# Re-ordering of the prologue and of batch 1 across four of the engine streams, with the class-table loads moved to another DMA queue

A Trainium2 kernel in raw Bass, reviewed for correctness before it was run.

## The reference

~~~python
import numpy as np
import jax
import jax.numpy as jnp
def _softmax(x, axis=-1):
    return jax.nn.softmax(x, axis=axis)
def _gelu(x):
    return jax.nn.gelu(x, approximate=True)
def _silu(x):
    return jax.nn.silu(x)
def _sigmoid(x):
    return jax.nn.sigmoid(x)
def _layernorm(x, axis=-1, eps=1e-05):
    m = jnp.mean(x, axis=axis, keepdims=True)
    v = jnp.var(x, axis=axis, keepdims=True)
    return (x - m) / jnp.sqrt(v + eps)
def _scatter_add(tgt, idx, src, axis=0):
    return tgt.at[idx].add(src)
def _segment_sum(src, seg, n):
    return jax.ops.segment_sum(src, seg, n)
kernel_name = 'mk_cond_resid_d1_seqx_r2_6b83ad'
def setup_inputs(seed: int=0):
    np.random.seed(seed)
    _w = jnp.asarray
    def _rec_inputs():
        import jax
        import jax.numpy as jnp
        _rk = jax.random.key(seed)
        x = 7.22e-05 + 1 * jax.random.normal(jax.random.fold_in(_rk, 1), (16, 512, 512), jnp.float32)
        _lenS = 512 - jax.random.randint(jax.random.fold_in(_rk, 7), (16,), 0, max(1, 512 // 4) + 1, jnp.int32)
        _lenS2 = 512 - jax.random.randint(jax.random.fold_in(_rk, 8), (16,), 0, max(1, 512 // 4) + 1, jnp.int32)
        itok_BxS_0_999 = jax.random.randint(jax.random.fold_in(_rk, 11), (16, 512), 0, 500, jnp.int32)
        itok_BxS_0_4 = jax.random.randint(jax.random.fold_in(_rk, 12), (16, 512), 0, 5, jnp.int32)
        cond_512 = 0.00199304 + 1.00034 * jax.random.normal(jax.random.fold_in(_rk, 14), (16, 256), jnp.float32)
        cond_64 = 0.0990542 + 1.04422 * jax.random.normal(jax.random.fold_in(_rk, 15), (16, 64), jnp.float32)
        fside_Bx32_0 = -0.136436 + 0.990155 * jax.random.normal(jax.random.fold_in(_rk, 16), (16, 32), jnp.float32)
        _validS = jnp.arange(512)[None, :] < _lenS[:, None]
        _validS2 = jnp.arange(512)[None, :] < _lenS2[:, None]
        _causal = jnp.tril(jnp.ones((512, 512), dtype=bool))
        mask_BxS_ik0 = jnp.where(jnp.broadcast_to(_validS[:, :], (16, 512)), 0, 1).astype(jnp.int32)
        return (x, itok_BxS_0_999, itok_BxS_0_4, cond_512, cond_64, fside_Bx32_0, mask_BxS_ik0)
    x, itok_BxS_0_999, itok_BxS_0_4, cond_512, cond_64, fside_Bx32_0, mask_BxS_ik0 = _rec_inputs()
    def _L0_cond_setup():
        import jax, jax.numpy as jnp
        import numpy as np
        EPS = 1e-05
        def _ln(x, g, b):
            m = jnp.mean(x, axis=-1, keepdims=True)
            v = jnp.mean((x - m) ** 2, axis=-1, keepdims=True)
            return (x - m) * jax.lax.rsqrt(v + EPS) * g + b
        def _mlp_ln(s, W1, b1, W2, b2, g, b):
            h = jax.nn.silu(s @ W1 + b1) @ W2 + b2
            return _ln(h, g, b)
        key = jax.random.key(seed)
        B, S, D = (4, 1024, 512)
        MEM, NOI, RES = (256, 64, 32)
        ks = jax.random.split(key, 40)
        ki = iter(range(40))
        def nrm(shape, scale=0.02):
            return jax.random.normal(ks[next(ki)], shape, jnp.float32) * scale
        def gamma(shape):
            return jnp.ones(shape, jnp.float32) + nrm(shape)
        inp = {'x': jax.random.normal(ks[next(ki)], (B, S, D), jnp.float32), 'pathway_ids': jax.random.randint(ks[next(ki)], (B, S), 0, 500), 'compartment_ids': jax.random.randint(ks[next(ki)], (B, S), 0, 5), 'time_steps': jax.random.randint(ks[next(ki)], (B, S), 0, 5), 'scale_type': jax.random.randint(ks[next(ki)], (B, S), 0, 3), 'memory_state': jax.random.normal(ks[next(ki)], (B, MEM), jnp.float32), 'noise_state': jax.random.normal(ks[next(ki)], (B, NOI), jnp.float32), 'resource_state': jax.random.normal(ks[next(ki)], (B, RES), jnp.float32), 'pw_g': gamma((500, D)), 'pw_b': nrm((500, D)), 'cp_g': gamma((5, D)), 'cp_b': nrm((5, D)), 'tm_g': gamma((5, D)), 'tm_b': nrm((5, D)), 'ms_g': gamma((3, D)), 'ms_b': nrm((3, D)), 'mem_W1': nrm((MEM, D)), 'mem_b1': jnp.zeros((D,)), 'mem_W2': nrm((D, D)), 'mem_b2': jnp.zeros((D,)), 'mem_g': gamma((D,)), 'mem_be': jnp.zeros((D,)), 'noi_W1': nrm((NOI, D)), 'noi_b1': jnp.zeros((D,)), 'noi_W2': nrm((D, D)), 'noi_b2': jnp.zeros((D,)), 'noi_g': gamma((D,)), 'noi_be': jnp.zeros((D,)), 'res_W1': nrm((RES, D)), 'res_b1': jnp.zeros((D,)), 'res_W2': nrm((D, D)), 'res_b2': jnp.zeros((D,)), 'res_g': gamma((D,)), 'res_be': jnp.zeros((D,)), 'int_W1': nrm((6 * D, D)), 'int_b1': jnp.zeros((D,)), 'int_W2': nrm((D, D)), 'int_b2': jnp.zeros((D,)), 'int_g': gamma((D,)), 'int_be': jnp.zeros((D,)), 'aw': jnp.ones((6,), jnp.float32) / 6.0}
        return inp
    _L0_cond_all = _L0_cond_setup()
    _L0_cond_in = {k: v for k, v in _L0_cond_all.items() if k in ('pw_g', 'pw_b', 'cp_g', 'cp_b', 'tm_g', 'tm_b', 'ms_g', 'ms_b', 'mem_W1', 'mem_b1', 'mem_W2', 'mem_b2', 'mem_g', 'mem_be', 'noi_W1', 'noi_b1', 'noi_W2', 'noi_b2', 'noi_g', 'noi_be', 'res_W1', 'res_b1', 'res_W2', 'res_b2', 'res_g', 'res_be', 'int_W1', 'int_b1', 'int_W2', 'int_b2', 'int_g', 'int_be', 'aw')}
    del _L0_cond_all
    return {'x': x, 'itok_BxS_0_999': itok_BxS_0_999, 'itok_BxS_0_4': itok_BxS_0_4, 'cond_512': cond_512, 'cond_64': cond_64, 'fside_Bx32_0': fside_Bx32_0, 'mask_BxS_ik0': mask_BxS_ik0, 'L0_cond_pw_g': _L0_cond_in['pw_g'], 'L0_cond_pw_b': _L0_cond_in['pw_b'], 'L0_cond_cp_g': _L0_cond_in['cp_g'], 'L0_cond_cp_b': _L0_cond_in['cp_b'], 'L0_cond_tm_g': _L0_cond_in['tm_g'], 'L0_cond_tm_b': _L0_cond_in['tm_b'], 'L0_cond_ms_g': _L0_cond_in['ms_g'], 'L0_cond_ms_b': _L0_cond_in['ms_b'], 'L0_cond_mem_W1': _L0_cond_in['mem_W1'], 'L0_cond_mem_b1': _L0_cond_in['mem_b1'], 'L0_cond_mem_W2': _L0_cond_in['mem_W2'], 'L0_cond_mem_b2': _L0_cond_in['mem_b2'], 'L0_cond_mem_g': _L0_cond_in['mem_g'], 'L0_cond_mem_be': _L0_cond_in['mem_be'], 'L0_cond_noi_W1': _L0_cond_in['noi_W1'], 'L0_cond_noi_b1': _L0_cond_in['noi_b1'], 'L0_cond_noi_W2': _L0_cond_in['noi_W2'], 'L0_cond_noi_b2': _L0_cond_in['noi_b2'], 'L0_cond_noi_g': _L0_cond_in['noi_g'], 'L0_cond_noi_be': _L0_cond_in['noi_be'], 'L0_cond_res_W1': _L0_cond_in['res_W1'], 'L0_cond_res_b1': _L0_cond_in['res_b1'], 'L0_cond_res_W2': _L0_cond_in['res_W2'], 'L0_cond_res_b2': _L0_cond_in['res_b2'], 'L0_cond_res_g': _L0_cond_in['res_g'], 'L0_cond_res_be': _L0_cond_in['res_be'], 'L0_cond_int_W1': _L0_cond_in['int_W1'], 'L0_cond_int_b1': _L0_cond_in['int_b1'], 'L0_cond_int_W2': _L0_cond_in['int_W2'], 'L0_cond_int_b2': _L0_cond_in['int_b2'], 'L0_cond_int_g': _L0_cond_in['int_g'], 'L0_cond_int_be': _L0_cond_in['int_be'], 'L0_cond_aw': _L0_cond_in['aw']}
def reference(x, itok_BxS_0_999, itok_BxS_0_4, cond_512, cond_64, fside_Bx32_0, mask_BxS_ik0, L0_cond_pw_g, L0_cond_pw_b, L0_cond_cp_g, L0_cond_cp_b, L0_cond_tm_g, L0_cond_tm_b, L0_cond_ms_g, L0_cond_ms_b, L0_cond_mem_W1, L0_cond_mem_b1, L0_cond_mem_W2, L0_cond_mem_b2, L0_cond_mem_g, L0_cond_mem_be, L0_cond_noi_W1, L0_cond_noi_b1, L0_cond_noi_W2, L0_cond_noi_b2, L0_cond_noi_g, L0_cond_noi_be, L0_cond_res_W1, L0_cond_res_b1, L0_cond_res_W2, L0_cond_res_b2, L0_cond_res_g, L0_cond_res_be, L0_cond_int_W1, L0_cond_int_b1, L0_cond_int_W2, L0_cond_int_b2, L0_cond_int_g, L0_cond_int_be, L0_cond_aw):
    import jax
    import jax.numpy as jnp
    def _L0_cond_ref(x, pathway_ids, compartment_ids, time_steps, scale_type, memory_state, noise_state, resource_state, pw_g, pw_b, cp_g, cp_b, tm_g, tm_b, ms_g, ms_b, mem_W1, mem_b1, mem_W2, mem_b2, mem_g, mem_be, noi_W1, noi_b1, noi_W2, noi_b2, noi_g, noi_be, res_W1, res_b1, res_W2, res_b2, res_g, res_be, int_W1, int_b1, int_W2, int_b2, int_g, int_be, aw):
        import jax, jax.numpy as jnp
        import numpy as np
        EPS = 1e-05
        def _ln(x, g, b):
            m = jnp.mean(x, axis=-1, keepdims=True)
            v = jnp.mean((x - m) ** 2, axis=-1, keepdims=True)
            return (x - m) * jax.lax.rsqrt(v + EPS) * g + b
        def _mlp_ln(s, W1, b1, W2, b2, g, b):
            h = jax.nn.silu(s @ W1 + b1) @ W2 + b2
            return _ln(h, g, b)
        h = _ln(x, pw_g[pathway_ids], pw_b[pathway_ids])
        h = _ln(h, cp_g[compartment_ids], cp_b[compartment_ids])
        t = _ln(x, tm_g[time_steps], tm_b[time_steps])
        m = x + _mlp_ln(memory_state, mem_W1, mem_b1, mem_W2, mem_b2, mem_g, mem_be)[:, None, :]
        n = x + _mlp_ln(noise_state, noi_W1, noi_b1, noi_W2, noi_b2, noi_g, noi_be)[:, None, :]
        r = x + _mlp_ln(resource_state, res_W1, res_b1, res_W2, res_b2, res_g, res_be)[:, None, :]
        s = _ln(x, ms_g[scale_type], ms_b[scale_type])
        w = jax.nn.softmax(aw)
        cat = jnp.concatenate([w[0] * h, w[1] * t, w[2] * m, w[3] * n, w[4] * r, w[5] * s], axis=-1)
        return _mlp_ln(cat, int_W1, int_b1, int_W2, int_b2, int_g, int_be)
    x = x + _L0_cond_ref(x, itok_BxS_0_999, itok_BxS_0_4, itok_BxS_0_4, mask_BxS_ik0, cond_512, cond_64, fside_Bx32_0, L0_cond_pw_g, L0_cond_pw_b, L0_cond_cp_g, L0_cond_cp_b, L0_cond_tm_g, L0_cond_tm_b, L0_cond_ms_g, L0_cond_ms_b, L0_cond_mem_W1, L0_cond_mem_b1, L0_cond_mem_W2, L0_cond_mem_b2, L0_cond_mem_g, L0_cond_mem_be, L0_cond_noi_W1, L0_cond_noi_b1, L0_cond_noi_W2, L0_cond_noi_b2, L0_cond_noi_g, L0_cond_noi_be, L0_cond_res_W1, L0_cond_res_b1, L0_cond_res_W2, L0_cond_res_b2, L0_cond_res_g, L0_cond_res_be, L0_cond_int_W1, L0_cond_int_b1, L0_cond_int_W2, L0_cond_int_b2, L0_cond_int_g, L0_cond_int_be, L0_cond_aw)
    return x
_drawn_inputs = setup_inputs
def setup_inputs(seed=0):
    import zlib
    import numpy as np
    out = dict(_drawn_inputs(seed))
    spreads = {'L0_cond_mem_b1': (0.0, 0.412),
     'L0_cond_mem_b2': (0.0, 0.1),
     'L0_cond_mem_be': (0.0, 0.8),
     'L0_cond_noi_b1': (0.0, 0.314),
     'L0_cond_noi_b2': (0.0, 0.1),
     'L0_cond_noi_be': (0.0, 0.703),
     'L0_cond_res_b1': (0.0, 0.378),
     'L0_cond_res_b2': (0.0, 0.1),
     'L0_cond_res_be': (0.0, 0.708),
     'L0_cond_int_b1': (0.0, 0.1),
     'L0_cond_int_b2': (0.0, 0.1),
     'L0_cond_int_be': (0.0, 0.1),
     'L0_cond_aw': (0.1666666716337204, 0.6)}
    factors = {'L0_cond_pw_g': 8.0,
     'L0_cond_pw_b': 8.0,
     'L0_cond_cp_g': 8.0,
     'L0_cond_cp_b': 8.0,
     'L0_cond_tm_g': 8.0,
     'L0_cond_tm_b': 8.0,
     'L0_cond_ms_g': 8.0,
     'L0_cond_ms_b': 8.0,
     'L0_cond_mem_g': 8.0,
     'L0_cond_noi_g': 8.0,
     'L0_cond_res_g': 8.0,
     'L0_cond_int_g': 4.424}
    for name, (base, spread) in spreads.items():
        noise = np.random.default_rng([zlib.crc32(name.encode()), seed]).standard_normal(out[name].shape)
        drawn = base * np.exp(spread * noise) if base else spread * noise
        out[name] = jnp.asarray(drawn.astype(out[name].dtype))
    for name, factor in factors.items():
        out[name] = (out[name] * factor).astype(out[name].dtype)
    return out
~~~

## The kernel before

This version passed the check below.

Parts that the change does not touch are left out, as marked.

~~~python
from contextlib import ExitStack
import numpy as np
import concourse.bass as bass
from concourse import mybir
from concourse.alu_op_type import AluOpType as ALU
BATCHES, TOKENS, D = 16, 512, 512
P = 128
TT = TOKENS // P
FT = D // P
KT = 4 * FT
PAIRS = KT // 2
SLOTS = 4
STAGE = 6
EPS = 1e-5
NETS = 3
NR = NETS * 32
ORDER = [("x", f) for f in range(FT)]
for _f in range(FT):
    ORDER += [("t", _f), ("s", _f)]
ORDER += [("h", f) for f in range(FT)]
MODS = KT - FT
TS0, H0 = 2, 6
WARM = (18, 4)
HI, LO, AGAIN, SCL = 0, 32, 64, 16
def build(nc, x, xT, ids, pid, small, small_at, tm_g, ms_g, rows, net_vecs, pw, cp, W1s, W2s, int_W1, int_W2, out):
    f32, f32r, i32 = mybir.dt.float32, mybir.dt.float32r, mybir.dt.int32
    ACT = mybir.ActivationFunctionType
    AX = mybir.AxisListType
    x_v = x.rearrange("b (p t) d -> b p t d", t=TT)
    out_v = out.rearrange("b (p t) d -> b p t d", t=TT)
    stats_dram = nc.dram_tensor("token_stats", (2, P, 2 * TT), f32, kind="Internal").ap()
    with ExitStack() as ctx:
        def sb(name, shape, dt=f32):
            return ctx.enter_context(nc.sbuf_tensor(name, shape, dt))
        def sem(name):
            return ctx.enter_context(nc.semaphore(name))
# ... lines 37 to 43 left out
        with ExitStack() as before:
            v_ring = before.enter_context(nc.sbuf_tensor("v_ring", [P, SLOTS, 2, TOKENS], f32))
        cat_lo = sb("cat_lo", [P, SLOTS, 2, TOKENS], f32r)
        with ExitStack() as prologue:
            def scratch(name, shape, dt=f32):
                return prologue.enter_context(nc.sbuf_tensor(name, shape, dt))
# ... lines 50 to 55 left out
        with ExitStack() as before:
            z_sb = before.enter_context(nc.sbuf_tensor("z_sb", [P, FT, TOKENS], f32))
        hid_lo = sb("hid_lo", [P, FT, TOKENS], f32r)
        w1_hi = sb("w1_hi", [P, KT, D], f32r)
        with ExitStack() as before:
            w1_raw = before.enter_context(nc.sbuf_tensor("w1_raw", [P, KT, D], f32))
        w1_lo = sb("w1_lo", [P, KT, D], f32r)
        with ExitStack() as before:
            keep = before.enter_context(nc.sbuf_tensor("keep", [P, NETS * FT, D], f32))
# ... lines 65 to 69 left out
        with ExitStack() as before:
            net_b2 = before.enter_context(nc.sbuf_tensor("net_b2", [NR, D], f32))
# ... lines 72 to 113 left out
        hid_ps = ctx.enter_context(nc.psum_tensor("hid_ps", [P, FT, D], f32))
        made_ps = ctx.enter_context(nc.psum_tensor("made_ps", [P, 2, TOKENS], f32))
        o_ps = ctx.enter_context(nc.psum_tensor("o_ps", [P, 2, D], f32))
# ... lines 117 to 232 left out
        SOURCE = {"h": 0, "t": 1, "s": 5}
        NET = [add(W1s[0], c * P) for c in range(2)] + [add(W1s[n], 0, W1s[n].shape[0]) for n in (1, 2)]
        NETW2 = [add(W2s[n], k * P) for k in range(FT) for n in range(NETS)]
        W2 = [add(int_W2, k * P) for k in range(FT)]
        PE_TILES = NET + NETW2
        MOD = [-1 - i for i in range(MODS)]
        ACT_TILES = MOD + W2
        DVE_TILES = MOD + W2
# ... lines 241 to 255 left out
        def _(sp):
            def load_x(b):
                wait(sp, ymul, TT * b)
                sp.dma_start(x_sb[:, :, :], x_v[b]).then_inc(x_in, 16)
            def load_ids(b):
                wait(sp, onehot_ready, b)
                wait(sp, scaled_ready, b)
                sp.dma_start(ids_sb[:, :], ids[b]).then_inc(ids_in, 16)
            def load_xT(b):
                wait(sp, v_done, FT * b)
                sp.dma_start(xc[:, :, :].rearrange("q f j -> q (f j)"), xT[b]).then_inc(xT_in, 16)
            def load_xT_half(i):
                sp.dma_start(xc[:, 2 * i:2 * i + 2, :].rearrange("q f j -> q (f j)"),
                             xT[0][:, 2 * i * TOKENS:(2 * i + 2) * TOKENS]).then_inc((xT_half_in, xT_in)[i], 16)
            def keep_load(k):
                for j in range(NETS):
                    row = (2 + j) * D + k * P
                    sp.dma_start(keep[:, NETS * k + j, :], int_W1[row:row + P, :]
                                 ).then_inc((sum_in if j == 0 else sum_more_in)[k], 16)
            def spread_stats(b):
                sp.wait_ge(x_packed, 4 * b + 2)
                sp.dma_start(stats_dram.rearrange("v p m -> p v m"),
                             x_pack[:, :, :, :].rearrange("p v s t -> p v (s t)")).then_inc(stats_out, 16)
                sp.wait_ge(stats_out, 16 * b)
                wait(sp, centred, FT * b)
                wait(sp, scaled_ready, b)
                for v in range(2):
                    sp.dma_start(stats_bc[64 * v:64 * v + 64, :, :, :].rearrange("q p s t -> q (p s t)"),
                                 stats_dram[v].rearrange("p m -> (p m)").partition_broadcast(64)
                                 ).then_inc(stats_in[v], 16)
            def store(b, t):
                sp.wait_ge(added[t], 16 * (b + 1))
                sp.dma_start(out_v[b][:, t, :], r_sb[:, t, :]).then_inc(stored[t], 16)
            def stage_load(n):
                src, rows_in_tile = tiles[n]
                if n >= STAGE:
                    released(sp, n - STAGE)
                sp.dma_start(stage[n % STAGE][0:rows_in_tile, :], src).then_inc(stage_in[n % STAGE], 16)
            def mod_load(i):
                kind, f = ORDER[i]
                row = SOURCE[kind] * D + f * P
                sp.dma_start(w1_raw[:, i, :], int_W1[row:row + P, :]).then_inc(mod_in[i - FT], 16)
            sp.dma_start(small_sb[:, :], small).then_inc(small_in, 16)
            load_xT_half(0)
            keep_load(0)
            load_x(0)
            keep_load(1)
            load_xT_half(1)
            load_ids(0)
            keep_load(2)
            keep_load(3)
            mod_load(FT)
            mod_load(FT + 1)
            for n in NET:
                stage_load(n)
            for i in range(FT + 2, FT + 6):
                mod_load(i)
            sp.dma_start(row_ids[:, :], pid).then_inc(row_ids_in, 16)
            for i in range(FT + 6, KT):
                mod_load(i)
            stage_load(NETW2[0])
            stage_load(NETW2[1])
            for i, v in enumerate((net_b2[:, :], net_g[:, :], net_be)):
                sp.dma_start(v, net_vecs[:, i, :]).then_inc(net_rows_in, 16)
            for n in NETW2[2:6]:
                stage_load(n)
            load_x(1)
            load_ids(1)
            for n in NETW2[6:8]:
                stage_load(n)
            load_xT(1)
            for n in NETW2[8:]:
                stage_load(n)
            for n in W2:
                stage_load(n)
            def chunk(b, first=False, last=False):
                if not (first or last):
                    load_x(b + 1)
                    load_ids(b + 1)
                    load_xT(b + 1)
                if not first:
                    store(b - 1, 0)
                if not last:
                    spread_stats(b + 1)
                if first:
                    sp.wait_ge(batch_rows, 1)
                    sp.dma_start(rows_bc[:, :, :], rows.partition_broadcast(P)).then_inc(rows_bc_in, 16)
                if not first:
                    for t in range(1, TT):
                        store(b - 1, t)
            chunk(0, first=True)
            chunk(1)
            with sp.Fori(0, BATCHES - 3) as i:
                chunk(i + 2)
            chunk(BATCHES - 1, last=True)
            for t in range(TT):
                sp.wait_ge(out_ready, TT * (BATCHES - 1) + t + 1)
                sp.dma_start(out_v[BATCHES - 1][:, t, :], r_sb[:, t, :]).then_inc(stored[t], 16)
            for t in range(TT):
                sp.wait_ge(stored[t], 16 * BATCHES)
        @block.gpsimd
        def _(pool):
# ... lines 358 to 362 left out
            def x_rstd(b):
                if isinstance(b, int) and b == 1:
                    pool.wait_ge(dev_diag, 1)
                    pool.wait_ge(rest_diag, 1)
                else:
                    wait(pool, stats_out, 16 * (b - 1))
                rstd(xaggr, TT * (b + 1), xve, xve_done, xrs, xrs_done, xmv, slice(0, TT), b + 1)
# ... lines 370 to 420 left out
            pool.memset(sel_all, 1.0).then_inc(sel_ready, 1)
            pool.memset(tab_raw, 0.0).then_inc(tab_cleared, 1)
            pool.memset(class_cols[:, :, :].bitcast(f32), 0.0).then_inc(cols_cleared, 1)
            pool.memset(minus_half[:, :], -0.5).then_inc(half_ready, 1)
# ... lines 425 to 442 left out
            for t in range(TT):
                y_rstd(0, t)
            def chunk(b, first=False, last=False):
                if not last:
                    path_ids(b + 1)
# ... lines 448 to 499 left out
        def _(act):
            def sum_first(k):
                act.wait_ge(sum_in[k], 16)
                act.activation(w1_raw[:, k, :], keep[:, NETS * k, :], ACT.Copy, scale=w_mix[:, 2:3]).then_inc(sum_begun, 1)
            def sum_high(k):
                act.wait_ge(sum_done, 2 * (k + 1))
                act.activation(w1_hi[:, k, :], w1_raw[:, k, :], ACT.Copy).then_inc(sum_hi_done, 1)
# ... lines 507 to 515 left out
            def nets_rows():
                act.wait_ge(pe_used, count(PE_TILES, NET[-1]))
                act.activation(net_h[:, :], o_ps[0:NR, 0, :], ACT.Copy).then_inc(net_hid_rows, 1)
            def nets_silu():
                act.wait_ge(net_hid_turned, 1)
                act.wait_ge(cols_cleared, 2)
                for i in range(NETS * FT):
                    at = i % FT * NR + i // FT * 32
                    act.activation(net_hidT[:, i, 0:BATCHES], o_ps[:, 0, at:at + BATCHES],
                                   ACT.Silu, bias=b1_cols[:, i:i + 1]).then_inc(net_silu, 1)
            def mean_diagonal():
# ... lines 527 to 535 left out
            def class_high():
                act.wait_ge(class_summed, 1)
                act.wait_ge(net_stats, 1)
                act.activation(class_bias[:, :], o_ps[:, 1, :], ACT.Copy).then_inc(class_bias_hi, 1)
            def batch_copy():
                act.wait_ge(batch_summed, 1)
                act.activation(net_h[:, :], o_ps[0:NR, 1, :], ACT.Copy).then_inc(batch_rows, 1)
            def x_high(b, i):
                act.wait_ge(xT_half_in if isinstance(b, int) and b == 0 and i == 0 else xT_in, 16 * (b + 1))
                wait(act, used, 6 * (b - 1) + 5 + i)
                act.activation(cat_hi[:, slot(i), :, :], xc[:, 2 * i:2 * i + 2, :], ACT.Copy).then_inc(x_hi_done, 1)
            def ts_high(b, j):
                act.wait_ge(v_done, FT * b + j + 1)
                act.activation(cat_hi[:, slot(TS0 + j), :, :], v_ring[:, slot(TS0 + j), :, :], ACT.Copy).then_inc(ts_hi_done, 1)
            def h_high(b, i):
                act.wait_ge(filled, 6 * b + FT + i + 1)
                act.wait_ge(used, 6 * b + 3 + i)
                act.activation(cat_hi[:, slot(H0 + i), :, :], made_ps[:, :, :], ACT.Copy).then_inc(h_hi_done, 1)
            def y_hat(b, t):
                act.wait_ge(yscaled, TT * b + t + 1)
                act.wait_ge(yrs_done, TT * b + t + 1)
                act.activation(y_sb[:, t, :], y_sb[:, t, :], ACT.Copy, scale=yrs[:, t:t + 1]).then_inc(yhat_done, 1)
            def hidden(b, h):
                act.wait_ge(hid_done, FT * b + h + 1)
                wait(act, second_done, TT * b)
                act.activation(z_sb[:, h, :], hid_ps[:, h, :], ACT.Silu,
                               bias=batch_bias[:, h, bass.ds(b, 1)]).then_inc(z_done, 1)
            def hidden_high(b, i):
                act.wait_ge(z_done, FT * b + 2 * i + 2)
                act.activation(hid_hi[:, 2 * i:2 * i + 2, :], z_sb[:, 2 * i:2 * i + 2, :], ACT.Copy).then_inc(hid_hi_done, 1)
            act.wait_ge(tab_cleared, 1)
            for base in (HI, LO, AGAIN):
                act.dma_start(tab_raw[base:base + 5, 0, :], tm_g).then_inc(table_in, 16)
                act.dma_start(tab_raw[base + SCL:base + SCL + 3, 1, :], ms_g).then_inc(table_in, 16)
            act.wait_ge(mix_max, 1)
            act.activation(w_mix, w_mix, ACT.Exp, bias=w_tmp[:, 0:1]).then_inc(mix_exp, 1)
            x_high(0, 0)
            act.wait_ge(mix_ready, 1)
            sum_first(0)
            act.wait_ge(table_in, 16 * 6)
            act.activation(class_tab[:, :, :], tab_raw, ACT.Copy).then_inc(tab_hi_done, 1)
            sum_high(0)
            sum_first(1)
            x_high(0, 1)
            sum_high(1)
            sum_first(2)
            mean_diagonal()
            sum_high(2)
            sum_first(3)
            rest_diagonal()
            sum_high(3)
            def first_chunk():
                w_high(4)
                w_high(5)
                ts_high(0, 0)
                nets_rows()
                w_high(6)
                w_high(7)
                ts_high(0, 1)
                w_high(8)
                w_high(9)
                nets_silu()
                w_high(10)
                w_high(11)
                ts_high(0, 2)
                w_high(12)
                w_high(13)
                w_high(14)
                w_high(15)
                ts_high(0, 3)
                for t in range(TT):
                    y_hat(0, t)
                h_high(0, 0)
                h_high(0, 1)
                class_high()
                x_high(1, 0)
                x_high(1, 1)
                batch_copy()
                for k in range(FT):
                    w2_high(k)
                act.wait_ge(batch_bias_ready, FT)
                for h in range(FT):
                    hidden(0, h)
            def chunk(b, last=False):
                hidden_high(b - 1, 0)
                ts_high(b, 0)
                hidden_high(b - 1, 1)
                y_hat(b, 0)
                y_hat(b, 1)
                ts_high(b, 1)
                ts_high(b, 2)
                y_hat(b, 2)
                y_hat(b, 3)
                ts_high(b, 3)
                h_high(b, 0)
                if not last:
                    x_high(b + 1, 0)
                h_high(b, 1)
                if not last:
                    x_high(b + 1, 1)
                    for h in range(FT):
                        hidden(b, h)
            def last_hidden(h):
                hidden(BATCHES - 1, h)
                act.wait_ge(z_done, FT * (BATCHES - 1) + h + 1)
                act.activation(hid_hi[:, h, :], z_sb[:, h, :], ACT.Copy).then_inc(last_hi_done, 1)
            first_chunk()
            chunk(1)
            with act.Fori(0, BATCHES - 3) as i:
                chunk(i + 2)
            chunk(BATCHES - 1, last=True)
            for h in range(FT):
                last_hidden(h)
        @block.vector
        def _(dve):
            def link(ins):
                links[0] += 1
                ins.then_inc(dve_chain, 1)
                dve.wait_ge(dve_chain, links[0])
            def x_stats(b, t):
                if t == 0:
                    dve.wait_ge(x_in, 16 * (b + 1))
# ... lines 658 to 674 left out
            def centre_tile(f):
                dve.wait_ge(x_lo_done, f // 2 + 1)
                dve.wait_ge(mean_spread, 1)
                dve.tensor_tensor(xc[:, f, :], xc[:, f, :], mean_ps, ALU.subtract).then_inc(centred, 1)
            def onehot_first():
                dve.wait_ge(ids_in, 16)
                dve.tensor_scalar(onehot[:, :], ids_sb[:, :], cls_val[:, 0:1], None, ALU.is_equal).then_inc(onehot_ready, 1)
# ... lines 682 to 689 left out
            def onehot_next(b):
                dve.wait_ge(ids_in, 16 * (b + 1))
                if isinstance(b, int) and b == 1:
                    dve.wait_ge(biased, FT - 1)
                    dve.wait_ge(hid_done, 1)
                else:
                    wait(dve, used, 6 * (b - 1) + 1)
                dve.tensor_scalar(onehot[:, :], ids_sb[:, :], cls_val[:, 0:1], None, ALU.is_equal).then_inc(onehot_ready, 1)
            def scaled_next(b):
                stats_here(b)
                wait(dve, filled, 6 * (b - 1) + FT)
                dve.scalar_tensor_tensor(scaled[:, :].rearrange("q (t p) -> q t p", t=TT),
                                         ids_sb[:, :].rearrange("q (t p) -> q t p", t=TT), cls_val[:, 0:1],
                                         stats_bc[:, :, 1, :].rearrange("q p t -> q t p"),
                                         ALU.is_equal, ALU.mult).then_inc(scaled_ready, 1)
            def ts_mult(b, j):
                dve.wait_ge(filled, 6 * b + j + 1)
                if j == 0 or (isinstance(b, int) and b == 0):
                    dve.wait_ge(centred, FT * b + (j + 1 if isinstance(b, int) and b == 0 else FT))
                if j < 2:
                    wait(dve, hid_done, FT * b)
                else:
                    dve.wait_ge(used, 6 * b + j - 1)
                dve.tensor_tensor(v_ring[:, slot(TS0 + j), :, :], made_ps[:, :, :],
                                  xc[:, j:j + 1, :].to_broadcast([P, 2, TOKENS]), ALU.mult).then_inc(v_done, 1)
            def ts_low(b, j):
                dve.wait_ge(ts_hi_done, FT * b + j + 1)
                dve.tensor_tensor(cat_lo[:, slot(TS0 + j), :, :], v_ring[:, slot(TS0 + j), :, :],
                                  cat_hi[:, slot(TS0 + j), :, :].bitcast(f32), ALU.subtract).then_inc(ts_lo_done, 1)
            def h_low(b, i):
                dve.wait_ge(h_hi_done, 2 * b + i + 1)
                dve.tensor_tensor(cat_lo[:, slot(H0 + i), :, :], made_ps[:, :, :],
                                  cat_hi[:, slot(H0 + i), :, :].bitcast(f32), ALU.subtract).then_inc(h_lo_done, 1)
            def y_mul(b, t):
                dve.wait_ge(rows_in[t], 16 * (b + 1))
                dve.wait_ge(xrs_done, b + 1)
                wait(dve, filled, 6 * b)
                dve.scalar_tensor_tensor(y_sb[:, t, :], x_sb[:, t, :], xmv[:, t, 0:1], pw_rows[:, t, 0:D],
                                         ALU.subtract, ALU.mult).then_inc(ymul, 1)
            def y_add(b, t):
                n = TT * b + t + 1
                dve.wait_ge(ymul, n)
# ... lines 732 to 737 left out
                dve.bn_aggr(ymv[:, t, :], yst[:, t, :]).then_inc(yaggr, 1)
            def y_norm(b, t):
                n = TT * b + t + 1
                dve.wait_ge(yaggr, n)
                dve.wait_ge(class_rows_in[t], 16 * (b + 1))
                dve.scalar_tensor_tensor(y_sb[:, t, :], y_sb[:, t, :], ymv[:, t, 0:1], pw_rows[:, t, 0:D],
                                         ALU.subtract, ALU.mult).then_inc(yscaled, 1)
            def hidden_low(b, i):
                dve.wait_ge(hid_hi_done, 2 * b + i + 1)
                dve.tensor_tensor(hid_lo[:, 2 * i:2 * i + 2, :], z_sb[:, 2 * i:2 * i + 2, :],
                                  hid_hi[:, 2 * i:2 * i + 2, :].bitcast(f32), ALU.subtract).then_inc(hid_lo_done, 1)
            def out_stats(b, t, o_in):
                n = TT * b + t + 1
                o = o_sb[:, t % 2, :]
# ... lines 752 to 779 left out
            def last_sum(t):
# ... lines 781 to 785 left out
                dve.scalar_tensor_tensor(r_sb[:, t, :], o_sb[:, t % 2, :], frs[:, t:t + 1], x_sb[:, t, :],
                                         ALU.mult, ALU.add).then_inc(out_ready, 1)
            def out_sum(b, t):
                n = TT * b + t + 1
                dve.wait_ge(fnum, n)
# ... lines 791 to 801 left out
            def tab_low():
                dve.wait_ge(tab_hi_done, 1)
                dve.tensor_tensor(class_tab[LO:LO + 32, :, :], tab_raw[LO:LO + 32, :, :],
                                  class_tab[LO:LO + 32, :, :].bitcast(f32), ALU.subtract).then_inc(tables_ready, 1)
            def sum_low(k):
                dve.wait_ge(sum_hi_done, k + 1)
# ... lines 808 to 826 left out
            def class_columns():
# ... lines 828 to 832 left out
                for cols, at, shift in groups:
                    for base in (HI, AGAIN):
                        dve.tensor_copy(cols[:, :, base + at:base + at + 5], shift).then_inc(cols_ready, 1)
                dve.wait_ge(cols_ready, 6)
                for cols, at, shift in groups:
                    dve.tensor_tensor(cols[:, :, LO + at:LO + at + 5], shift,
                                      cols[:, :, HI + at:HI + at + 5].bitcast(f32),
                                      ALU.subtract).then_inc(cols_ready, 1)
            def class_rows():
                dve.wait_ge(class_bias_hi, 1)
                dve.tensor_tensor(class_bias[AGAIN:AGAIN + 32, :], o_ps[AGAIN:AGAIN + 32, 1, :],
                                  class_bias[AGAIN:AGAIN + 32, :].bitcast(f32),
                                  ALU.subtract).then_inc(class_bias_ready, 1)
            def nets_stats():
                dve.wait_ge(pe_used, count(PE_TILES, NETW2[-1]))
                dve.wait_ge(net_rows_in, 16 * 3)
                link(dve.tensor_tensor(net_h[:, :], o_ps[0:NR, 0, :], net_b2[:, :], ALU.add))
                link(dve.bn_stats(nst[0:NR, :], net_h[:, :]))
                dve.bn_aggr(nmv[0:NR, :], nst[0:NR, :]).then_inc(net_stats, 1)
# ... lines 852 to 857 left out
            def nets_weigh():
                dve.wait_ge(net_turned, 1)
                turned = o_ps[:, 0, 0:FT * NR].rearrange("p (k q) -> p k q", q=NR)
                for n in range(NETS):
                    cols = slice(32 * n, 32 * n + BATCHES)
                    dve.tensor_scalar(mT[:, :, cols], turned[:, :, cols], w_mix[:, 2 + n:3 + n], None,
                                      ALU.mult).then_inc(mT_ready, 1)
            def add_b1():
                dve.wait_ge(batch_turned, 1)
                for h in range(FT):
                    dve.tensor_scalar(batch_bias[:, h, :], o_ps[:, 0, h * BATCHES:(h + 1) * BATCHES],
                                      ib1_cols[:, h:h + 1], None, ALU.add).then_inc(batch_bias_ready, 1)
            links = [0]
            dve.wait_ge(small_in, 16)
            link(dve.reduce_max(w_tmp[:, 1:2], w_mix, AX.X))
            dve.tensor_scalar(w_tmp[:, 0:1], w_tmp[:, 1:2], -1.0, None, ALU.mult).then_inc(mix_max, 1)
            dve.wait_ge(mix_exp, 1)
            link(dve.reduce_sum(w_tmp[:, 2:3], w_mix, AX.X))
            link(dve.reciprocal(w_tmp[:, 3:4], w_tmp[:, 2:3]))
            dve.tensor_scalar(w_mix, w_mix, w_tmp[:, 3:4], None, ALU.mult).then_inc(mix_ready, 1)
            dve.wait_ge(mix_ready, 1)
            def first_chunk():
                class_columns()
                x_low(0, 0)
                sum_blocks(0)
                x_stats(0, 0)
                sum_low(0)
                x_stats(0, 1)
                x_stats(0, 2)
                x_stats(0, 3)
                sum_blocks(1)
                tab_low()
                sum_low(1)
                x_low(0, 1)
                sum_blocks(2)
                dev_diagonal()
                sum_low(2)
                sum_blocks(3)
                scaled_first()
                sum_low(3)
                centre_tile(0)
                w_low(4)
                w_low(5)
                ts_mult(0, 0)
                onehot_first()
                centre_tile(1)
                ts_low(0, 0)
                ts_mult(0, 1)
                w_low(6)
                w_low(7)
                centre_tile(2)
                ts_low(0, 1)
                centre_tile(3)
                w_low(8)
                w_low(9)
                dve.wait_ge(tables_ready, 1)
                y_mul(0, 0)
                y_mul(0, 1)
                ts_mult(0, 2)
                y_mul(0, 2)
                y_mul(0, 3)
                ts_low(0, 2)
                w_low(10)
                w_low(11)
                y_add(0, 0)
                ts_mult(0, 3)
                y_add(0, 1)
                ts_low(0, 3)
                y_add(0, 2)
                y_add(0, 3)
                w_low(12)
                for t in range(TT):
                    y_norm(0, t)
                w_low(13)
                nets_stats()
                h_low(0, 0)
                w_low(14)
                w_low(15)
                x_stats(1, 0)
                h_low(0, 1)
                nets_norm()
                class_rows()
                for t in range(1, TT):
                    x_stats(1, t)
                x_low(1, 0)
                nets_weigh()
                x_low(1, 1)
                onehot_next(1)
                y_mul(1, 0)
                y_mul(1, 1)
                add_b1()
                centre(1)
                scaled_next(1)
            def chunk(b, last=False):
                ts_mult(b, 0)
                hidden_low(b - 1, 0)
                ts_low(b, 0)
                hidden_low(b - 1, 1)
                if isinstance(b, int) and b == 1:
                    for k in range(FT):
                        w2_low(k)
                    y_add(b, 0)
                    y_add(b, 1)
                    y_norm(b, 0)
                    y_norm(b, 1)
                    dve.wait_ge(rows_bc_in, 16)
                y_mul(b, 2)
                y_mul(b, 3)
                ts_mult(b, 1)
                y_add(b, 2)
                ts_low(b, 1)
                y_add(b, 3)
                y_norm(b, 2)
                ts_mult(b, 2)
                y_norm(b, 3)
                ts_low(b, 2)
                out_stats(b - 1, 0, o_ps[:, 0, :])
                if not last:
                    x_stats(b + 1, 0)
                    x_stats(b + 1, 1)
                ts_mult(b, 3)
                out_sum(b - 1, 0)
                ts_low(b, 3)
                out_stats(b - 1, 1, o_ps[:, 1, :])
                if not last:
                    x_stats(b + 1, 2)
                    x_stats(b + 1, 3)
                out_sum(b - 1, 1)
                out_stats(b - 1, 2, o_ps[:, 0, :])
                h_low(b, 0)
                out_sum(b - 1, 2)
                if not last:
                    x_low(b + 1, 0)
                h_low(b, 1)
                out_stats(b - 1, 3, o_ps[:, 1, :])
                if not last:
                    onehots(b + 1)
                    y_mul(b + 1, 0)
                    y_mul(b + 1, 1)
                out_sum(b - 1, 3)
                if not last:
                    x_low(b + 1, 1)
                    centre(b + 1)
                    y_add(b + 1, 0)
                    y_add(b + 1, 1)
                    y_norm(b + 1, 0)
                    y_norm(b + 1, 1)
            first_chunk()
            chunk(1)
            with dve.Fori(0, BATCHES - 3) as i:
                chunk(i + 2)
            chunk(BATCHES - 1, last=True)
            for t in range(TT):
                offset_x(t)
            for h in range(FT):
# ... lines 1013 to 1019 left out
        def _(pe):
            def nets_hidden():
                for c in range(NETS + 1):
                    n, depth = max(c - 1, 0), tiles[NET[c]][1]
                    stage_wait(pe, NET[c])
                    pe.matmul(o_ps[32 * n:32 * n + 32, 0, :], sT[0:depth, c, :], stage[NET[c] % STAGE][0:depth, :],
                              start=(c != 1), stop=(c != 0)).then_inc(pe_used, 1)
            def nets_hidden_turn():
                pe.wait_ge(net_hid_rows, 1)
                for k in range(FT):
                    ins = pe.transpose(o_ps[:, 0, k * NR:(k + 1) * NR], net_h[:, k * P:(k + 1) * P], ident[0:NR, 0:NR])
                ins.then_inc(net_hid_turned, 1)
            def class_sum(i):
                if i == 0:
                    pe.wait_ge(cols_ready, 9)
                pe.wait_ge(dve_used, count(DVE_TILES, MOD[i]))
                pe.matmul(o_ps[:, 1, :], class_cols[:, i, :], w1_hi[:, FT + i, :], start=(i == 0), stop=False)
                ins = pe.matmul(o_ps[:, 1, :], class_cols[:, i, :], w1_lo[:, FT + i, :], start=False, stop=(i == MODS - 1))
                if i == MODS - 1:
                    ins.then_inc(class_summed, 1)
            def nets_output(i):
# ... lines 1041 to 1044 left out
                stage_wait(pe, NETW2[i])
                pe.matmul(o_ps[32 * n:32 * n + 32, 0, :], net_hidT[:, n * FT + k, :], stage[NETW2[i] % STAGE],
                          start=(k == 0), stop=(k == FT - 1)).then_inc(pe_used, 1)
            def nets_turn():
                pe.wait_ge(m_rows, 1)
                for k in range(FT):
                    ins = pe.transpose(o_ps[:, 0, k * NR:(k + 1) * NR], net_h[:, k * P:(k + 1) * P], ident[0:NR, 0:NR])
                ins.then_inc(net_turned, 1)
            def batch_sum(i):
# ... lines 1054 to 1062 left out
            def batch_turn():
# ... lines 1064 to 1067 left out
                ins.then_inc(batch_turned, 1)
            def fill(b, j):
                if j == 0:
                    wait(pe, h_lo_done, 2 * b)
# ... lines 1072 to 1100 left out
            def pair_ready(b, n):
                if n < TS0:
                    pe.wait_ge(x_lo_done, 2 * b + n + 1)
                elif n < H0:
                    pe.wait_ge(ts_lo_done, FT * b + n - TS0 + 1)
            def pair(b, n):
                pair_ready(b, n)
                for k in (2 * n, 2 * n + 1):
# ... lines 1109 to 1157 left out
            def last_pairs(b, h):
# ... lines 1159 to 1171 left out
                else:
                    first_part(KT - 1, h, stop=True).then_inc(hid_done, 1)
            def second(b, t):
                if t == 0:
                    pe.wait_ge(hid_lo_done, 2 * (b + 1))
# ... lines 1177 to 1179 left out
                cols = slice(t * P, (t + 1) * P)
                acc = o_ps[:, t % 2, :]
                for k in range(FT):
                    pe.matmul(acc, hid_hi[:, k, cols], w2_hi[:, k, :], start=(k == 0), stop=False)
# ... lines 1184 to 1200 left out
            def first_chunk():
# ... lines 1202 to 1212 left out
                x_high_part(3)
                fill(0, 0)
                x_low_part(3)
                nets_hidden()
                fill(0, 1)
                pair(0, 2)
                nets_hidden_turn()
                fill(0, 2)
                pair(0, 3)
                fill(0, 3)
                for i in range(6):
                    nets_output(i)
                pair(0, 4)
                pair(0, 5)
                for i in range(6, NETS * FT):
                    nets_output(i)
                fill_h(0, 0)
                for i in range(6):
                    class_sum(i)
                fill_h(0, 1)
                for i in range(6, MODS):
                    class_sum(i)
                last_pairs(0, 0)
                nets_turn()
                last_pairs(0, 1)
                for i in range(NETS * FT):
                    batch_sum(i)
                last_pairs(0, 2)
                batch_turn()
                last_pairs(0, 3)
            def chunk(b, last=False):
                if isinstance(b, int) and b == 1:
                    first_pair(b)
                    fill(b, 0)
                else:
                    fill(b, 0)
                    first_pair(b)
                fill(b, 1)
                pair(b, 1)
                second(b - 1, 0)
                fill(b, 2)
                pair(b, 2)
                second(b - 1, 1)
                fill(b, 3)
                pair(b, 3)
                second(b - 1, 2)
                pair(b, 4)
                fill_h(b, 0)
                half_pair(b, 5, 0)
                fill_h(b, 1)
                half_pair(b, 5, 1)
                second(b - 1, 3)
                for h in range(FT):
                    last_pairs(b, h)
                if last:
                    for t in range(TT):
                        last_second(t)
            first_chunk()
            chunk(1)
            with pe.Fori(0, BATCHES - 3) as i:
                chunk(i + 2)
            chunk(BATCHES - 1, last=True)
_NETS = ["mem", "noi", "res"]
def kernel(**inputs):
    import concourse.bacc as bacc
    from concourse.bass_utils import run_bass_kernel_spmd
    nc = bacc.Bacc("TRN2", target_bir_lowering=False, num_devices=1)
    arrays = {}
    def put(name, a):
        a = np.ascontiguousarray(a)
        arrays[name] = a
        return nc.dram_tensor(name, a.shape, mybir.dt.from_np(a.dtype), kind="ExternalInput").ap()
    def given(name):
        return np.asarray(inputs[name])
# ... lines 1287 to 1299 left out
    class_of = np.full((P, 1), -1.0, np.float32)
    for base in (HI, LO, AGAIN):
        for name, at in (("tm_g", base), ("ms_g", base + SCL)):
            n = len(cond(name))
            class_of[at:at + n, 0] = np.arange(n)
# ... lines 1305 to 1326 left out
    args = dict(
# ... lines 1328 to 1341 left out
        out=nc.dram_tensor("out", (BATCHES, TOKENS, D), mybir.dt.float32, kind="ExternalOutput").ap(),
# ... lines 1343 to 1347 left out
~~~

## The change

The change shortens the start of the pipeline. The six class-table DMAs leave the ScalarE stream for the SP queue, and the first weight sum is rounded before the tables are copied. In the first chunk VectorE multiplies the first made tile before it splits weights 4 and 5. For batch 1 alone, ScalarE, VectorE and TensorE get their own order: time/scale tiles 1 to 3 are multiplied and split earlier, and the second layer of batch 0 comes later. The steady loop keeps its order.

~~~diff
--- before.py
+++ after.py
@@ -298,8 +298,12 @@
             sp.dma_start(small_sb[:, :], small).then_inc(small_in, 16)
             load_xT_half(0)
             keep_load(0)
             load_x(0)
+            sp.wait_ge(tab_cleared, 1)
+            for base in (HI, LO, AGAIN):
+                sp.dma_start(tab_raw[base:base + 5, 0, :], tm_g).then_inc(table_in, 16)
+                sp.dma_start(tab_raw[base + SCL:base + SCL + 3, 1, :], ms_g).then_inc(table_in, 16)
             keep_load(1)
             load_xT_half(1)
             load_ids(0)
             keep_load(2)
@@ -562,20 +566,16 @@
                                bias=batch_bias[:, h, bass.ds(b, 1)]).then_inc(z_done, 1)
             def hidden_high(b, i):
                 act.wait_ge(z_done, FT * b + 2 * i + 2)
                 act.activation(hid_hi[:, 2 * i:2 * i + 2, :], z_sb[:, 2 * i:2 * i + 2, :], ACT.Copy).then_inc(hid_hi_done, 1)
-            act.wait_ge(tab_cleared, 1)
-            for base in (HI, LO, AGAIN):
-                act.dma_start(tab_raw[base:base + 5, 0, :], tm_g).then_inc(table_in, 16)
-                act.dma_start(tab_raw[base + SCL:base + SCL + 3, 1, :], ms_g).then_inc(table_in, 16)
             act.wait_ge(mix_max, 1)
             act.activation(w_mix, w_mix, ACT.Exp, bias=w_tmp[:, 0:1]).then_inc(mix_exp, 1)
             x_high(0, 0)
             act.wait_ge(mix_ready, 1)
             sum_first(0)
+            sum_high(0)
             act.wait_ge(table_in, 16 * 6)
             act.activation(class_tab[:, :, :], tab_raw, ACT.Copy).then_inc(tab_hi_done, 1)
-            sum_high(0)
             sum_first(1)
             x_high(0, 1)
             sum_high(1)
             sum_first(2)
@@ -619,15 +619,24 @@
             def chunk(b, last=False):
                 hidden_high(b - 1, 0)
                 ts_high(b, 0)
                 hidden_high(b - 1, 1)
-                y_hat(b, 0)
-                y_hat(b, 1)
-                ts_high(b, 1)
-                ts_high(b, 2)
-                y_hat(b, 2)
-                y_hat(b, 3)
-                ts_high(b, 3)
+                if isinstance(b, int) and b == 1:
+                    ts_high(b, 1)
+                    y_hat(b, 0)
+                    y_hat(b, 1)
+                    ts_high(b, 2)
+                    ts_high(b, 3)
+                    y_hat(b, 2)
+                    y_hat(b, 3)
+                else:
+                    y_hat(b, 0)
+                    y_hat(b, 1)
+                    ts_high(b, 1)
+                    ts_high(b, 2)
+                    y_hat(b, 2)
+                    y_hat(b, 3)
+                    ts_high(b, 3)
                 h_high(b, 0)
                 if not last:
                     x_high(b + 1, 0)
                 h_high(b, 1)
@@ -895,19 +904,19 @@
                 sum_blocks(3)
                 scaled_first()
                 sum_low(3)
                 centre_tile(0)
+                ts_mult(0, 0)
                 w_low(4)
                 w_low(5)
-                ts_mult(0, 0)
-                onehot_first()
                 centre_tile(1)
                 ts_low(0, 0)
                 ts_mult(0, 1)
                 w_low(6)
                 w_low(7)
                 centre_tile(2)
                 ts_low(0, 1)
+                onehot_first()
                 centre_tile(3)
                 w_low(8)
                 w_low(9)
                 dve.wait_ge(tables_ready, 1)
@@ -948,41 +957,65 @@
                 add_b1()
                 centre(1)
                 scaled_next(1)
             def chunk(b, last=False):
-                ts_mult(b, 0)
-                hidden_low(b - 1, 0)
-                ts_low(b, 0)
-                hidden_low(b - 1, 1)
                 if isinstance(b, int) and b == 1:
+                    ts_mult(b, 0)
+                    hidden_low(b - 1, 0)
+                    ts_low(b, 0)
+                    hidden_low(b - 1, 1)
                     for k in range(FT):
                         w2_low(k)
+                    ts_mult(b, 1)
                     y_add(b, 0)
+                    ts_low(b, 1)
                     y_add(b, 1)
                     y_norm(b, 0)
                     y_norm(b, 1)
+                    ts_mult(b, 2)
+                    y_mul(b, 2)
+                    y_mul(b, 3)
+                    ts_low(b, 2)
+                    y_add(b, 2)
+                    y_add(b, 3)
                     dve.wait_ge(rows_bc_in, 16)
-                y_mul(b, 2)
-                y_mul(b, 3)
-                ts_mult(b, 1)
-                y_add(b, 2)
-                ts_low(b, 1)
-                y_add(b, 3)
-                y_norm(b, 2)
-                ts_mult(b, 2)
-                y_norm(b, 3)
-                ts_low(b, 2)
-                out_stats(b - 1, 0, o_ps[:, 0, :])
-                if not last:
+                    out_stats(b - 1, 0, o_ps[:, 0, :])
+                    ts_mult(b, 3)
+                    y_norm(b, 2)
+                    y_norm(b, 3)
+                    ts_low(b, 3)
                     x_stats(b + 1, 0)
                     x_stats(b + 1, 1)
-                ts_mult(b, 3)
-                out_sum(b - 1, 0)
-                ts_low(b, 3)
-                out_stats(b - 1, 1, o_ps[:, 1, :])
-                if not last:
+                    out_sum(b - 1, 0)
+                    out_stats(b - 1, 1, o_ps[:, 1, :])
                     x_stats(b + 1, 2)
                     x_stats(b + 1, 3)
+                else:
+                    ts_mult(b, 0)
+                    hidden_low(b - 1, 0)
+                    ts_low(b, 0)
+                    hidden_low(b - 1, 1)
+                    y_mul(b, 2)
+                    y_mul(b, 3)
+                    ts_mult(b, 1)
+                    y_add(b, 2)
+                    ts_low(b, 1)
+                    y_add(b, 3)
+                    y_norm(b, 2)
+                    ts_mult(b, 2)
+                    y_norm(b, 3)
+                    ts_low(b, 2)
+                    out_stats(b - 1, 0, o_ps[:, 0, :])
+                    if not last:
+                        x_stats(b + 1, 0)
+                        x_stats(b + 1, 1)
+                    ts_mult(b, 3)
+                    out_sum(b - 1, 0)
+                    ts_low(b, 3)
+                    out_stats(b - 1, 1, o_ps[:, 1, :])
+                    if not last:
+                        x_stats(b + 1, 2)
+                        x_stats(b + 1, 3)
                 out_sum(b - 1, 1)
                 out_stats(b - 1, 2, o_ps[:, 0, :])
                 h_low(b, 0)
                 out_sum(b - 1, 2)
@@ -1243,21 +1276,31 @@
             def chunk(b, last=False):
                 if isinstance(b, int) and b == 1:
                     first_pair(b)
                     fill(b, 0)
+                    pair(b, 1)
+                    fill(b, 1)
+                    pair(b, 2)
+                    fill(b, 2)
+                    second(b - 1, 0)
+                    pair(b, 3)
+                    fill(b, 3)
+                    second(b - 1, 1)
+                    pair(b, 4)
+                    second(b - 1, 2)
                 else:
                     fill(b, 0)
                     first_pair(b)
-                fill(b, 1)
-                pair(b, 1)
-                second(b - 1, 0)
-                fill(b, 2)
-                pair(b, 2)
-                second(b - 1, 1)
-                fill(b, 3)
-                pair(b, 3)
-                second(b - 1, 2)
-                pair(b, 4)
+                    fill(b, 1)
+                    pair(b, 1)
+                    second(b - 1, 0)
+                    fill(b, 2)
+                    pair(b, 2)
+                    second(b - 1, 1)
+                    fill(b, 3)
+                    pair(b, 3)
+                    second(b - 1, 2)
+                    pair(b, 4)
                 fill_h(b, 0)
                 half_pair(b, 5, 0)
                 fill_h(b, 1)
                 half_pair(b, 5, 1)
~~~

## The check

The check is the build for the chip, then a run in the instruction-level simulator with its race detector on. The run must end, and the outputs must be finite and agree with the reference within bounds. The ways it can end:

A. it passes
B. a data race: two accesses to the same memory (SBUF, PSUM or DRAM) that nothing orders, a PSUM bank conflict among them
C. a semaphore race: a wait that different increments can meet, or an increment or clear that is not ordered with a wait and can change what the wait sees
D. deadlock or hang: instructions wait on each other for ever, whether the build finds the cycle, the simulator stops, or the run times out
E. NaN or inf turns up in an output or on the way
F. wrong values: finite, but they differ from the reference by more than the check allows
G. a read of memory that was never written or still holds another tile's data, or an access out of bounds
H. the build refuses the kernel: no space, an operand or instruction that the hardware rules do not allow, or a check of the builder such as low-precision accumulation
I. the chip stops the program with an error

## The review, before the run

**Table loads.** `tab_raw` is cleared by the pool memset that increments `tab_cleared`. SP now waits `tab_cleared >= 1` before its six DMAs, and ScalarE still waits `table_in, 16 * 6`. Six DMAs times 16 is 96, the full total, so no partial count can satisfy the wait.
- The visible pool code clears `tab_raw` right after `sel_all`, with no wait on SP shown. A pool wait on a later SP load, such as `row_ids_in`, would be needed to make a cycle.
- `y_mul(0, 0)` is still behind `dve.wait_ge(tables_ready, 1)`, in case `tab_raw` shares bytes with a later buffer.

**`sum_high(0)` before the table copy.** It needs `sum_done >= 2` from `sum_blocks(0)`. That sits behind `class_columns` and `x_low(0, 0)` on VectorE, and neither visibly depends on the tables. `tab_low` has its own `tab_hi_done` wait. `sum_blocks(1)` needs `sum_first(1)`, which follows the copy, so no cycle forms. Before the change `sum_high(0)` already finished before `tab_low` read `tab_raw`, because `sum_low(0)` lies between them. An overlap of `w1_hi[:, 0]` with `tab_raw` would therefore have failed already.

**First chunk on VectorE.** `ts_mult(0, 0)` waits `filled >= 1` and `centred >= 1`, so the read of `centre_tile(0)`'s result is ordered. `fill(0, 0)` comes before `pair(0, 2)`, the first visible pair to need tiles 4 and 5. The order of the `w_low` calls is unchanged, so the `count(DVE_TILES, ...)` values hold. `onehot_first` moves later. `load_ids(1)` waits on it, but SP first waits `ymul >= 4` in `load_x(1)`, which comes after it anyway.

**Batch 1, counts.** TensorE keeps the relative order of fills (`filled` 7 to 12), pairs (`used` 7 to 12) and seconds (`second_done` 1 to 4). VectorE keeps the order of `ts_mult`, `ts_low`, `y_add` and `y_norm`.

**Batch 1, walk.**
- `fill(1,1)` needs `ts_mult(1,0)`, VectorE's first step. `pair(1,2)` needs `ts_lo_done` 5.
- `ts_mult(1,1)` waits `filled` 8. `ts_low(1,1)` waits `ts_hi_done` 6, which ScalarE now gives before `y_hat(1,0)`.
- `ts_mult(1,2)` waits `filled` 9 and `used` 7. `fill(1,2)` lies before `second(0,0)` and `pair(1,3)`.
- `ts_low(1,2)` needs `ts_high(1,2)`, behind `y_hat(1,0)` and `y_hat(1,1)`. Both `y_norm`s are earlier on VectorE.
- `out_stats(0,0)` needs `second(0,0)`, which TensorE reaches after `fill(1,2)`.
- `ts_mult(1,3)` waits `filled` 10 and `used` 8. `fill(1,3)` follows `pair(1,3)`, which needs `ts_lo_done` 6.
- `second(0,1)` precedes `out_stats(0,1)`. `pair(1,4)` needs `ts_lo_done` 7. `second(0,2)` reuses bank 0 of `o_ps` after `out_stats(0,0)`, already past.
- `fill_h(1,0)` needs the four `y_hat`s. `y_hat(1,3)` follows `ts_high(1,3)` (`v_done` 8) and `y_norm(1,3)`. None of these wait on `out_sum`.

**Ring reuse.** `slot` repeats every four pairs. `ts_mult(1,2)` and `ts_mult(1,3)` wait for pairs 0 and 1. `h_high(1, i)` waits `used` 9 + i, and `x_high(2, i)` waits 11 + i. All still name the right pair.

**SP in chunk 1.** `load_x(2)` waits `ymul` 8 and `load_xT(2)` waits `v_done` 8. Both are met before the VectorE step that needs the load.

**`rows_bc_in`.** The wait moved later but still precedes `out_stats(0,0)`, which is where the output rows are first needed.

**Numerics.** The visible arithmetic is unchanged, and PSUM accumulation within `hid_ps`, `made_ps` and `o_ps` keeps its order.

**Least trust.** The pool stream is mostly not shown. ScalarE's `y_hat(1,1)` must now be possible before `y_add(1,2)`, because `ts_low(1,2)` stands between them. Before, `y_add(1,2)` came ahead of the blocking `ts_low(1,1)`. It deadlocks only if the pool puts work needing tile 2 ahead of `y_rstd(1,1)`. Per-tile calls make that unlikely.

Chances: A 88%, B 4%, C 1%, D 5%, E 0.3%, F 1%, G 0.3%, H 0.3%, I 0.1%.

Forecast: A

## The result

The version passed the check.

## An earlier try

An earlier version of this change deadlocked:

~~~text
DeadlockException: Deadlock detected!
simulate(): machine quiescent with 45 timeline(s) still parked — deadlock:
  core 0 I-1434: parked on SemWait { wait: SyncWait { sync_type: semaphore, id: 224, ant_name: Some("ts_hi_done"), wait_mode: sem_ge_imm, wait_value: Some(6), wait_reg: None }, receive_overhead_ns: 7 }
  core 0 I-1436: parked on DeviceAcquire { device: Engine { engine: DVE, component: WAIT_STAGE }, role: OTHER, parts: DeviceParts { mask: 65535, mode: 0 } }
  core 0 I-1438: parked on DeviceAcquire { device: Engine { engine: DVE, component: WAIT_STAGE }, role: OTHER, parts: DeviceParts { mask: 65535, mode: 0 } }
  core 0 I-143: parked on SemWait { wait: SyncWait { sync_type: semaphore, id: 212, ant_name: Some("ymul"), wait_mode: sem_ge_imm, wait_value: Some(8), wait_reg: None }, receive_overhead_ns: 0 }
  core 0 I-1440: parked on DeviceAcquire { device: Engine { engine: DVE, component: WAIT_STAGE }, role: OTHER, parts: DeviceParts { mask: 65535, mode: 0 } }
  core 0 I-2541: parked on DeviceAcquire { device: Engine { engine: PE, component: WAIT_STAGE }, role: OTHER, parts: DeviceParts { mask: 65535, mode: 0 } }
[cut]
~~~

From that version to this one:

~~~diff
--- before.py
+++ after.py
@@ -614,25 +614,34 @@
                 for k in range(FT):
                     w2_high(k)
                 act.wait_ge(batch_bias_ready, FT)
                 for h in range(FT):
                     hidden(0, h)
             def chunk(b, last=False):
                 hidden_high(b - 1, 0)
                 ts_high(b, 0)
                 hidden_high(b - 1, 1)
-                y_hat(b, 0)
-                y_hat(b, 1)
-                ts_high(b, 1)
-                ts_high(b, 2)
-                y_hat(b, 2)
-                y_hat(b, 3)
-                ts_high(b, 3)
+                if isinstance(b, int) and b == 1:
+                    ts_high(b, 1)
+                    y_hat(b, 0)
+                    y_hat(b, 1)
+                    ts_high(b, 2)
+                    ts_high(b, 3)
+                    y_hat(b, 2)
+                    y_hat(b, 3)
+                else:
+                    y_hat(b, 0)
+                    y_hat(b, 1)
+                    ts_high(b, 1)
+                    ts_high(b, 2)
+                    y_hat(b, 2)
+                    y_hat(b, 3)
+                    ts_high(b, 3)
                 h_high(b, 0)
                 if not last:
                     x_high(b + 1, 0)
                 h_high(b, 1)
                 if not last:
                     x_high(b + 1, 1)
                     for h in range(FT):
                         hidden(b, h)
             def last_hidden(h):
~~~

## Which parts matter

Each of these was run through the same check:

- the change without its part at lines 302 to 302 (from `keep_load(1)`) of the kernel before: deadlocked ("DeadlockException: Deadlock detected! / simulate(): machine quiescent with 17 timeline(s) still parked — deadlock: /   core 0 I-1185: parked on SemWait { wait: SyncWait { sync_type: semaphore, id: 141, ant_name: Some("sum_begun"), wait_mode: sem_ge_imm, wait_value: Some(2), wait_reg: None }, receive_overhead_ns: 11 }")
- the change without its part at lines 566 to 577 (from `act.wait_ge(tab_cleared, 1)`) of the kernel before: failed with a data race ("RaceCondition: Single-core race (core 0) / WRITE(y_sb) without proper synchronization with prior op WRITE(y_sb) that updates table_in to 16, but this WRITE only waited on table_in >= 0. Both are SDMA packets (numbered per (queue, engine) ring, over the whole run, in the order their producers registered them): prior is packets on HWDGE queue of Activation (qActDynamicHW) engines 0,1,2,3,4 (#0 on engine 0); current is packets on HWDGE queue of SP (qSPDynamicHW) engines 0,1,2,3,4 (#6 on engine 0): different DMA queues, and nothing but a waited semaphore ord")
- the change without its part at lines 623 to 902 (from `y_hat(b, 0)`) of the kernel before: deadlocked ("DeadlockException: Deadlock detected! / simulate(): machine quiescent with 45 timeline(s) still parked — deadlock: /   core 0 I-1436: parked on SemWait { wait: SyncWait { sync_type: semaphore, id: 224, ant_name: Some("ts_hi_done"), wait_mode: sem_ge_imm, wait_value: Some(6), wait_reg: None }, receive_overhead_ns: 7 }")

## Why

The riskiest place is the pairing of the new VectorE order in batch 1 with the ScalarE order.

- On VectorE, `ts_low(b, 1)` now comes before `y_norm(b, 0)`. It waits `ts_hi_done >= FT * 1 + 1 + 1 = 6`, which only `ts_high(1, 1)` supplies.
- On ScalarE, the old order has `y_hat(b, 0)` before `ts_high(b, 1)`. `y_hat(1, 0)` waits `yscaled >= TT * 1 + 0 + 1 = 5`, which only `y_norm(1, 0)` supplies.

With the old ScalarE order, VectorE stops at `ts_low(1, 1)`, ahead of the `y_norm` that ScalarE needs. ScalarE stops at `y_hat(1, 0)`, ahead of the `ts_high` that VectorE needs. The earlier try parked on exactly `ts_hi_done` with `wait_value: Some(6)`. The park on `ymul` 8, whose engine the message does not name, fits SP's `load_x(2)`, which waits for `y_mul(1, 3)`, later on VectorE.

The version that passed puts `ts_high(b, 1)` first, so its only wait is `v_done >= 6`, from a `ts_mult(1, 1)` that VectorE has already passed. The run without lines 623 to 902 also undoes the early `ts_mult(0, 0)` and, by the line numbers, leaves `onehot_first` in twice, but it parks on the same wait and value.

The second pair is safe either way by the code shown. `y_norm(1, 2)` and `y_norm(1, 3)` stand before `ts_low(b, 3)`, so moving `ts_high(b, 3)` ahead of `y_hat(b, 2)` is not needed for liveness (not run).

The earlier rounding does not overwrite a live `cat_hi` slot. `ts_high` waits only for `v_done`, but `ts_mult(1, 1)` waited for `hid_done` 4, `ts_mult(1, 2)` for `used` 7 and `ts_mult(1, 3)` for `used` 8. With `slot` repeating every `SLOTS` pairs (its definition is left out), the slot's last reader is therefore done before `v_done` counts.

On TensorE, each fill stands before any step that needs its product. `fill(1, 2)` comes before `second(0, 0)`, and `fill(1, 3)` before `second(0, 1)`. VectorE in turn reaches `out_stats(b - 1, 0, ...)` after `ts_mult(1, 2)`, and `out_stats(b - 1, 1, ...)` after `ts_mult(1, 3)`. No run shows the new VectorE order with the old TensorE order.

The table loads are ordered by `sp.wait_ge(tab_cleared, 1)` after the memset, and by `act.wait_ge(table_in, 16 * 6)` before the copy. Six loads give 96, the full total, so no partial count can meet the wait.

- Without the SP part, no engine loads the tables. ScalarE's `table_in` wait stands before `sum_first(1)`, which alone brings `sum_begun` to 2, and that run parks on `sum_begun` 2.
- With the ScalarE loads kept as well (that run also puts `sum_high(0)` back after the table copy), both queues write the same bytes, and the tool reports a race on `WRITE(y_sb)`. The report places `tab_raw` inside `y_sb`. So, by the code shown, the first batch's rows are kept off tables still being read by the `tab_hi_done` wait in `tab_low`, for ScalarE's copy, and by `dve.wait_ge(tables_ready, 1)` before `y_mul(0, 0)`, for the read in `tab_low` itself.

In the first chunk, `ts_mult(0, 0)` carries its own waits on `filled` and `centred`. The pass shows that `fill(0, 1)` does not need the postponed `onehot_first`.

Not settled: the share of the TensorE reorder, of `sum_high(0)` and of the moved `rows_bc_in` wait taken alone, and whether dropping the `tab_cleared` wait on SP would be caught (not run).

## On a chip

The cross-engine hand-offs shown are semaphore waits, so by the code their order does not rest on simulated timing; whether the new order is faster on a chip is shown by nothing here. The Trainium skill's page "PSUM — Partial Sum Buffer" says two engines on one bank and quadrant at the same time raise an error on hardware, and for `o_ps` in batch 1 avoiding that rests on the waits inside `second` and `out_stats`, partly left out above.

## The review in hindsight

The forecast was right. The deciding step is the walk's line that `ts_low(1,1)` waits `ts_hi_done` 6, "which ScalarE now gives before `y_hat(1,0)`". The earlier try shows that this is exactly where the change hangs without the ScalarE reorder.

The step was right and enough for the forecast. The review did not add that the old ScalarE order would have closed a cycle through `yscaled` 5 and `y_norm(1, 0)`. Its least trust went to the pool stream, where no run shows a fault.

One gap is real. For `onehot_first` the review checked only `load_ids(1)`. `ts_mult(0, 1)` now also stands before `onehot_first` and waits `filled` 2, so a `fill(0, 1)` that needed `onehot_ready` would have closed a cycle. Most of the body of `fill` is left out, so the review could only have named the question; the pass answers it.

Its guess that `tab_raw` might share bytes with a later buffer agrees with the race report, which calls the buffer `y_sb`; the report says nothing of `tables_ready`.

## What to carry to other kernels

When one engine's stream is re-ordered, write the partner stream beside it. For each wait that moved earlier, find the producer and check that nothing ahead of it waits for something the first engine now does later. Here a changed VectorE order needed a matching ScalarE order, and without it both engines stopped.
When DMA loads move to another queue, check that each load is issued exactly once and that the waits it needs stand in front of it there: here, with neither queue loading, the waiters hung, and with both loading, the writes raced.
